# A change to a kernel

A Trainium2 kernel in raw Bass. Each change is traced through the code before it is run; then its result is given, and at the end why.

## The inputs

From the reference program:

~~~python
kernel_name = 'mk_vit_tower_d4_tok_img768_r4_85742b'
~~~

The reference program's inputs, by name, type and shape:

~~~text
x: float32 [64, 64, 64, 3]
L0_tok_W: float32 [768, 192]
L0_tok_b: float32 [192]
L0_tok_pos_emb: float32 [16, 192]
L0_attn_delay_weights: int32 [1, 192]
L0_attn_membrane_potentials: float32 [1, 192]
L0_attn_decay_constant: float32 []
L0_attn_Wq: float32 [192, 192]
L0_attn_Wk: float32 [192, 192]
L0_attn_Wv: float32 [192, 192]
L0_attn_Wo: float32 [192, 192]
L0_attn_bo: float32 [192]
L0_ffn_router_w: float32 [8, 192]
L0_ffn_router_b: float32 [8]
L0_ffn_expert_w: float32 [8, 192, 192]
L0_ffn_expert_b: float32 [8, 192]
L1_attn_Wqkv: float32 [576, 192]
L1_attn_Wproj: float32 [192, 192]
L1_attn_bproj: float32 [192]
L1_attn_s_q: float32 []
L1_attn_s_k: float32 []
L1_attn_s_v: float32 []
L1_attn_s_attn: float32 []
L1_attn_s_after: float32 []
L1_ffn_attn_q: float32 [4, 192, 768]
L1_ffn_attn_k: float32 [4, 192, 768]
L1_ffn_attn_v: float32 [4, 192, 768]
L1_ffn_attn_o: float32 [4, 768, 192]
L1_ffn_ffn_wi: float32 [4, 192, 768]
L1_ffn_ffn_wo: float32 [4, 768, 192]
L1_ffn_ln1: float32 [4, 192]
L1_ffn_ln2: float32 [4, 192]
L1_ffn_ln_f: float32 [192]
L1_ffn_rel_emb: float32 [32, 12]
L1_ffn_gate_w: float32 [2, 192, 8]
L1_ffn_moe_w1: float32 [2, 8, 192, 768]
L1_ffn_moe_w2: float32 [2, 8, 768, 192]
L2_attn_Wq: float32 [192, 192]
L2_attn_bq: float32 [192]
L2_attn_Wk: float32 [192, 192]
L2_attn_bk: float32 [192]
L2_attn_Wv: float32 [192, 192]
L2_attn_bv: float32 [192]
L2_attn_Wo: float32 [192, 192]
L2_attn_bo: float32 [192]
L2_ffn_Wr: float32 [16, 192]
L2_ffn_W1: float32 [16, 192, 768]
L2_ffn_b1: float32 [16, 768]
L2_ffn_W2: float32 [16, 768, 192]
L2_ffn_b2: float32 [16, 192]
L3_attn_wq: float32 [192, 192]
L3_attn_bq: float32 [192]
L3_attn_wk: float32 [192, 192]
L3_attn_bk: float32 [192]
L3_attn_wv: float32 [192, 192]
L3_attn_bv: float32 [192]
L3_attn_wo: float32 [192, 192]
L3_attn_bo: float32 [192]
L3_ffn_router_w: float32 [16, 192]
L3_ffn_w1: float32 [192, 3072]
L3_ffn_w2: float32 [3072, 192]
~~~

## The kernel

This version passes the check below. Parts that the changes do not touch are left out, as marked.

~~~python
from contextlib import ExitStack
import concourse.bass as bass
from concourse import mybir
import numpy as np
ALU = mybir.AluOpType
ACT = mybir.ActivationFunctionType
# ... lines 7 to 12 stand in the diff
TOK = BATCH * SEQ
NT = TOK // P
CH = 96
HALF = 512
PATCH_CHUNKS = 8
FF = 768
FC = FF // P
HEADS = 12
HPU = 3
# ... lines 22 to 27 stand in the diff
def allocate(nc, ctx):
    k = Kern()
    k.nc = nc
    def sb(name, shape, dt=F32):
        return ctx.enter_context(nc.sbuf_tensor(name, shape, dt))
    def sem(name):
        return ctx.enter_context(nc.semaphore(name))
    k.bank = [ctx.enter_context(nc.psum_tensor(f"bank{i}", [P, HALF], F32)) for i in range(8)]
    k.h = sb("h", [P, NT, DIM])
    k.z = sb("z", [P, NT, DIM])
    k.xn = sb("xn", [P, NT, DIM])
# ... lines 39 to 44 left out
    k.lnw = sb("lnw", [CH, 2])
    k.ident = sb("ident", [P, P])
# ... lines 47 to 50 left out
    k.headmask = sb("headmask", [CH, 2, 6])
    k.rope = sb("rope", [CH, 4, SEQ])
    k.before = [sb(f"before{n}", [P, n_e, n_e]) for n, n_e in enumerate((8, 16, 16))]
    k.scal = sb("scal", [P, 8])
    k.feat = sb("feat", [CH, 9, 2])
    k.bias = sb("bias", [P, DIM])
    k.logits = sb("logits", [P, NT, 16])
    k.ex = sb("ex", [P, NT, 16])
    k.cw = sb("cw", [P, NT, 16])
    k.cwT = sb("cwT", [16, TOK])
    k.bout = sb("bout", [16, DIM])
    k.rb = sb("rb", [P, 16])
    k.wr = sb("wr", [CH, 2, 16])
    k.red = sb("red", [P, 4, NT])
# ... lines 65 to 70 stand in the diff
    k.wA = sb("wA", [P, 6 * FF])
# ... lines 72 to 78 stand in the diff
        k.sems.append(s)
# ... lines 80 to 86 stand in the diff
    assert len(k.sem_range) == len(nums)
    return k
def end_phase(k):
    k.nc.all_engine_barrier(sems_to_clear=k.sem_range)
def issue_loads(sp, k, loads):
    for dst, src in loads:
        sp.dma_start(dst, src).then_inc(k.loaded, 16)
    if loads:
        sp.wait_ge(k.loaded, 16 * len(loads))
def chain(eng, sem):
    count = [0]
    def link(ins, n=1):
        count[0] += 1
        ins.then_inc(sem, 1)
        eng.wait_ge(sem, count[0])
    return link
def load_phase(k, loads):
    with k.nc.Block(no_gpsimd_drain=True) as block:
        @block.sync
# ... lines 106 to 112 stand in the diff
            for j in range(HPU):
# ... lines 114 to 119 stand in the diff
    with nc.Block(no_gpsimd_drain=True) as block:
        @block.sync
        def _(sp):
            issue_loads(sp, k, loads)
        @block.tensor
        def _(pe):
            for t in range(NT):
                for c in range(PATCH_CHUNKS):
                    mm = pe.matmul(k.bank[t][:, 0:DIM], patches[:, c, t * P:(t + 1) * P], w[:, c, :],
                                   start=(c == 0), stop=(c == PATCH_CHUNKS - 1))
                mm.then_inc(k.turned, 1)
        @block.vector
        def _(dve):
            link = chain(dve, k.dve_step)
            link(dve.tensor_tensor(pos[:], pos[:], k.bias[:], ALU.add))
            for t in range(NT):
                dve.wait_ge(k.turned, t + 1)
                dve.tensor_tensor(k.h[:, t, :], k.bank[t][:, 0:DIM], pos[:], ALU.add)
    end_phase(k)
def norm_stats(k, dve, link, src, eps, rms):
# ... lines 140 to 146 left out
    if rms:
        link(dve.tensor_tensor(k.var[:], mean, mean, ALU.mult))
        link(dve.tensor_tensor(k.var[:], k.var[:], var, ALU.add))
        dve.tensor_scalar(k.var[:], k.var[:], eps, None, ALU.add).then_inc(k.std_in, 1)
    else:
        dve.tensor_scalar(k.var[:], var, eps, None, ALU.add).then_inc(k.std_in, 1)
    dve.wait_ge(k.std_out, 1)
    link(dve.reciprocal(k.rstd[:], k.std[:]))
def norm_phase(k, src, eps, rms=False, dst=None, loads=()):
# ... lines 156 to 161 left out
    with nc.Block(no_gpsimd_drain=True) as block:
        @block.sync
        def _(sp):
            issue_loads(sp, k, loads)
        @block.scalar
        def _(act):
            act.wait_ge(k.std_in, 1)
            act.activation(k.std[:], k.var[:], ACT.Sqrt).then_inc(k.std_out, 1)
            for n in range(2):
                act.wait_ge(k.turned, 4 * (n + 1))
                if rms:
                    act.activation(out_T(0, n), bank_of(0, n), ACT.Copy, scale=k.lnw[:, 0:1])
                else:
                    act.activation(out_T(0, n), bank_of(0, n), ACT.Copy)
        @block.vector
        def _(dve):
            link = chain(dve, k.dve_step)
            norm_stats(k, dve, link, src, eps, rms)
            for t in range(NT):
                if rms:
                    ins = dve.tensor_scalar(k.xn[:, t, :], src[:, t, :], k.rstd[:, t:t + 1], None, ALU.mult)
                else:
                    ins = dve.tensor_scalar(k.xn[:, t, :], src[:, t, :], k.mv[:, t, 0:1], k.rstd[:, t:t + 1],
                                            ALU.subtract, ALU.mult)
                ins.then_inc(k.normed, 1)
            for n in range(2):
                dve.wait_ge(k.turned, 4 * (n + 1))
# ... lines 189 to 193 left out
        def _(pe):
            for t in range(NT):
                pe.wait_ge(k.normed, t + 1)
                for c in range(2):
                    mm = pe.transpose(k.bank[2 * (t // 4) + c][0:CH, (t % 4) * P:(t % 4 + 1) * P],
                                      k.xn[:, t, c * CH:(c + 1) * CH], k.ident[:])
                mm.then_inc(k.turned, 1)
    end_phase(k)
def final_norm_phase(k, eps):
    with k.nc.Block(no_gpsimd_drain=True) as block:
        @block.scalar
        def _(act):
            act.wait_ge(k.std_in, 1)
            act.activation(k.std[:], k.var[:], ACT.Sqrt).then_inc(k.std_out, 1)
        @block.vector
        def _(dve):
            link = chain(dve, k.dve_step)
            norm_stats(k, dve, link, k.z, eps, True)
            for t in range(NT):
                last = dve.scalar_tensor_tensor(k.xn[:, t, :], k.z[:, t, :], k.rstd[:, t:t + 1], k.bias[:],
                                                ALU.mult, ALU.mult)
            link(last)
            dve.tensor_tensor(k.h[:], k.h[:], k.xn[:], ALU.add)
    end_phase(k)
def attention_phase(k, units, width, dim, units_per_bank, heads_in, score, masks, value, ctx_out, prep=None,
# ... lines 219 to 228 left out
    with nc.Block(no_gpsimd_drain=True) as block:
        @block.sync
        def _(sp):
            issue_loads(sp, k, loads)
        @block.gpsimd
        def _(pool):
            if prep is not None:
                for u in range(units):
                    if u >= 3:
                        pool.wait_ge(k.scores, u - 2)
                    prep(pool, u, kmask[u % 3]).then_inc(k.masked_k, 1)
# ... lines 240 to 272 left out
        def _(act):
            for u in range(units):
                act.wait_ge(k.max_done, u + 1)
                if u >= P_RING:
                    act.wait_ge(k.p_turned, u - P_RING + 1)
                for j in range(width):
                    ins = act.activation(pbuf[u % P_RING][:, j * P:(j + 1) * P], s_bank(u)[:, j * P:(j + 1) * P],
                                         ACT.Exp, bias=k.nmax[:, u, j:j + 1], accum_out=k.rsum[:, u, j:j + 1])
                ins.then_inc(k.exp_done, 1)
        @block.vector
        def _(dve):
            link = chain(dve, k.dve_step)
            for s in range(units + 4):
# ... lines 286 to 296 left out
                if u >= 0 and u % units_per_bank == units_per_bank - 1:
                    b = u // units_per_bank
                    first = b * units_per_bank
# ... lines 300 to 305 left out
def out_projection_phase(k, tiles, chunks, rows, ctx, w, dst, bias, loads=()):
    nc = k.nc
    per_bank = min(chunks, 3)
    nb = chunks // per_bank
    def turn_bank(i, c):
        return k.bank[(i % 2) * nb + c // per_bank][0:rows, (c % per_bank) * P:(c % per_bank + 1) * P]
    with nc.Block(no_gpsimd_drain=True) as block:
        @block.sync
        def _(sp):
            issue_loads(sp, k, loads)
        @block.gpsimd
        def _(pool):
            if bias is not None:
                for t in tiles:
                    pool.tensor_tensor(dst[:, t, :], dst[:, t, :], bias[:], ALU.add).then_inc(k.pool_step, 1)
# ... lines 321 to 350 left out
        def _(dve):
            for i, t in enumerate(tiles):
                if bias is not None:
                    dve.wait_ge(k.pool_step, i + 1)
                dve.wait_ge(k.pv_done, i + 1)
                dve.tensor_tensor(dst[:, t, :], k.bank[4 + i % 2][:, 0:DIM], dst[:, t, :],
                                  ALU.add).then_inc(k.evacuated_v, 1)
# ... lines 358 to 366 left out
def narrow_heads_attention(k, qT, kT, v, maskb, ctx, loads=()):
# ... lines 368 to 379 left out
def rope_projection_phase(k, w, biases, rope, qT, kT, v, loads=()):
# ... lines 381 to 386 left out
    with nc.Block(no_gpsimd_drain=True) as block:
        @block.sync
        def _(sp):
            issue_loads(sp, k, loads)
# ... lines 391 to 422 left out
        def _(pool):
            for i, (which, m, n) in enumerate(jobs):
                pool.wait_ge(k.evacuated_v, 2 * i + 2)
                pool.tensor_tensor((qT, kT)[which][:, m, n * HALF:(n + 1) * HALF], k.tmp[i % 2][0:CH, 0, :],
                                   k.tmp[i % 2][0:CH, 1, :], ALU.add).then_inc(k.pool_step, 1)
    end_phase(k)
def delay_bits_phase(k, delays, mem):
    with k.nc.Block(no_gpsimd_drain=True) as block:
# ... lines 431 to 446 left out
def delay_phase(k, dT, loads):
    steps = (16, 8, 4, 2, 1)
    widths = (31, 23, 19, 17, 16)
    with k.nc.Block(no_gpsimd_drain=True) as block:
        @block.sync
        def _(sp):
            issue_loads(sp, k, loads)
        @block.scalar
        def _(act):
            for i in range(5):
                for c in range(2):
                    if i:
                        act.wait_ge(k.evacuated_v, 2 * (i - 1) + c + 1)
                    act.activation(k.moved[:, c, :, 0:widths[i]],
                                   k.xe[:, c, :, steps[i]:steps[i] + widths[i]], ACT.Copy,
                                   scale=k.bit[:, i, c:c + 1]).then_inc(k.evacuated_a, 1)
        @block.vector
        def _(dve):
            for i in range(5):
                for c in range(2):
                    dve.wait_ge(k.evacuated_a, 2 * i + c + 1)
                    stay = k.xe[:, c, :, 0:widths[i]]
                    out = stay if i < 4 else dT[:, c, :].rearrange("p (b s) -> p b s", s=SEQ)
                    dve.scalar_tensor_tensor(out, stay, k.nbit[:, i, c:c + 1], k.moved[:, c, :, 0:widths[i]],
                                             ALU.mult, ALU.add).then_inc(k.evacuated_v, 1)
    end_phase(k)
def l0_projection_phase(k, w, dT, qT, kT, v):
    jobs = [(which, m, n) for which in range(2) for m in range(2) for n in range(2)]
    with k.nc.Block(no_gpsimd_drain=True) as block:
        @block.tensor
        def _(pe):
            for i, (which, m, n) in enumerate(jobs):
# ... lines 479 to 481 left out
                mm.then_inc(k.turned, 1)
            for t in range(NT):
# ... lines 484 to 487 left out
                mm.then_inc(k.turned, 1)
        @block.scalar
        def _(act):
            for i, (which, m, n) in enumerate(jobs):
                if i == 4:
                    act.wait_ge(k.half_sum, 1)
                act.wait_ge(k.turned, i + 1)
                src = k.bank[i][0:CH, :]
# ... lines 496 to 498 left out
                else:
                    act.activation(kT[:, m, n * HALF:(n + 1) * HALF], src, ACT.Identity, scale=float(DIM ** -0.5),
                                   bias=k.mp[:, m:m + 1]).then_inc(k.evacuated_a, 1)
        @block.vector
        def _(dve):
# ... lines 504 to 510 left out
            dve.tensor_scalar(k.mp[:], k.mp[:], 0.1, None, ALU.mult).then_inc(k.half_sum, 1)
            for i in range(NT // 2):
                dve.wait_ge(k.turned, len(jobs) + 2 * i + 2)
                dve.tensor_copy(v[:, 2 * i:2 * i + 2, :].rearrange("p t d -> p (t d)"), k.bank[i][:, 0:2 * DIM])
    end_phase(k)
def l0_attention(k, qT, kT, v, ctx):
# ... lines 517 to 521 left out
                               kT[:, c, t * P:(t + 1) * P], start=False, stop=(j == 1 and c == 1))
        return mm
    def ctx_out(b, bank, inv):
        return (bank.rearrange("p (t d) -> p t d", t=2), ctx[:, 2 * b:2 * b + 2, :],
                inv.rearrange("p u j -> p (u j)").unsqueeze(2).broadcast_to([P, 2, DIM]))
# ... lines 527 to 533 stand in the diff
    with nc.Block(no_gpsimd_drain=True) as block:
        @block.sync
        def _(sp):
            issue_loads(sp, k, loads)
        @block.tensor
        def _(pe):
            for t in range(NT):
                for c in range(2):
# ... lines 542 to 547 stand in the diff
                    mm = pe.transpose(k.bank[1 + t // 4][0:n_e, (t % 4) * P:(t % 4 + 1) * P], cw[:, t, :],
                                      k.ident[:])
                mm.then_inc(k.turned, 1)
        @block.scalar
        def _(act):
            act.wait_ge(k.std_in, 1)
            act.activation(ex, ex, ACT.Exp).then_inc(k.std_out, 1)
            if want_T:
                act.wait_ge(k.turned, 2)
                for n in range(2):
                    act.activation(k.cwT[0:n_e, n * HALF:(n + 1) * HALF], k.bank[1 + n][0:n_e, :], ACT.Copy)
        @block.vector
        def _(dve):
            link = chain(dve, k.dve_step)
            dve.wait_ge(k.turned, 1)
# ... lines 563 to 574 left out
            a, b = (x[:].rearrange("p (t e f) -> p t e f", t=NT, f=n_e) for x in
                    (k.rank_a[:, 0:NT * n_e * n_e], k.rank_b[:, 0:NT * n_e * n_e]))
            dve.tensor_tensor(a, other, mine, ALU.is_gt)
            link(dve.tensor_tensor(b, other, mine, ALU.is_equal))
# ... lines 579 to 584 stand in the diff
            if norm != "all":
                link(dve.tensor_reduce(k.red[:, 2, :], cw, AX_X, ALU.add))
            if norm == "probs":
                link(dve.scalar_tensor_tensor(k.red[:, 2, :], k.red[:, 1, :], 1e-9, k.red[:, 2, :],
                                              ALU.mult, ALU.add))
            den = k.red[:, 1, :] if norm == "all" else k.red[:, 2, :]
# ... lines 591 to 596 stand in the diff
    with k.nc.Block(no_gpsimd_drain=True) as block:
        @block.sync
        def _(sp):
            issue_loads(sp, k, loads)
        @block.tensor
        def _(pe):
            i = 0
            for t in range(NT):
                for p in range(pairs + 1):
                    if i >= 8:
                        pe.wait_ge(k.evacuated_v, i - 7)
# ... lines 608 to 614 left out
                    mm.then_inc(k.turned, 1)
                    i += 1
        @block.vector
        def _(dve):
            link = chain(dve, k.dve_step)
            i = 0
            for t in range(NT):
                for p in range(pairs + 1):
                    dve.wait_ge(k.turned, i + 1)
                    if p == 0:
                        link(dve.tensor_tensor(k.h[:, t, :], k.bank[i % 8][:, 0:DIM], k.h[:, t, :], ALU.add))
                    else:
                        for s in range(2):
                            e = 2 * (p - 1) + s
                            link(dve.scalar_tensor_tensor(k.h[:, t, :], k.bank[i % 8][:, s * DIM:(s + 1) * DIM],
                                                          k.cw[:, t, e:e + 1], k.h[:, t, :], ALU.mult, ALU.add))
# ... lines 631 to 655 stand in the diff
    units = 2 * slots
    n_g = len(groups)
    per_bank = min(n_g, 2)
    banks = 4 * (n_g // per_bank)
# ... lines 660 to 662 left out
    def first(pe, r, u):
# ... lines 664 to 666 left out
        for m in range(FC):
            g = (r * units + u) * FC + m
            pe.wait_ge(k.hid_step, g + 1)
# ... lines 670 to 672 left out
            mm.then_inc(k.l1_done, 1)
    def second(pe, r, u):
        s = u // 2
        pe.wait_ge(k.hid_step, 4 + (r * units + u + 1) * FC)
        for t in range(4):
            for b in range(n_g // per_bank):
                i = t * (n_g // per_bank) + b
                pe.wait_ge(k.acc_step, start - 4 * per_bank + ((r * units + u) * banks + i + 1) * per_bank)
# ... lines 681 to 686 left out
                mm.then_inc(k.l2_done, 1)
    with nc.Block(no_gpsimd_drain=True) as block:
        @block.sync
        def _(sp):
            for s in range(slots):
                sp.sem_inc(k.w_loaded[s], 16)
            if rounds > 1:
                with sp.Fori(0, rounds - 1) as r:
                    for s in range(slots):
                        sp.wait_ge(k.acc_step, start + (r * units + 2 * (s + 1)) * unit_steps)
                        w1, w2, b1 = expert(2 * r + 2 + s)
                        sp.dma_start(k.w1[s][:], w1).then_inc(k.w_loaded[s], 16)
                        sp.dma_start(k.w2[s][:], w2).then_inc(k.w_loaded[s], 16)
# ... lines 700 to 705 stand in the diff
                first(pe, r, 0)
                for u in range(units):
                    if u + 1 < units:
                        first(pe, r, u + 1)
# ... lines 710 to 716 left out
        def _(act):
            act.sem_inc(k.hid_step, 4)
            def body(r):
                for u in range(units):
                    act.wait_ge(k.acc_step, (r * units + u + 1) * unit_steps)
                    for m in range(FC):
                        act.wait_ge(k.l1_done, (r * units + u) * FC + m + 1)
                        src = k.bank[(u * FC + m) % 4][:]
                        if use_b1:
                            ins = act.activation(k.hT[u % 2][:, m, :], src, func, bias=k.b1[u // 2][:, m:m + 1])
                        else:
                            ins = act.activation(k.hT[u % 2][:, m, :], src, func)
                        ins.then_inc(k.hid_step, 1)
# ... lines 730 to 735 left out
        def _(dve):
            dve.sem_inc(k.acc_step, start)
            def body(r):
                for u in range(units):
                    for t in range(4):
                        tile = 4 * (u % 2) + t
                        for b in range(n_g // per_bank):
                            i = t * (n_g // per_bank) + b
                            dve.wait_ge(k.l2_done, (r * units + u) * banks + i + 1)
                            for j in range(per_bank):
                                step = ((r * units + u) * banks + i) * per_bank + j
                                dve.wait_ge(k.acc_step, start + step - (3 if n_g == 1 else 0))
                                src = k.bank[4 + (u * banks + i) % 4][:, j * DIM:(j + 1) * DIM]
                                out = dst[:, tile, :]
                                if weighted:
                                    col = (slots * r + u // 2) * n_g + b * per_bank + j
                                    ins = dve.scalar_tensor_tensor(out, src, k.cw[:, tile, bass.ds(col, 1)], out,
                                                                   ALU.mult, ALU.add)
                                else:
                                    ins = dve.tensor_tensor(out, src, out, ALU.add)
                                ins.then_inc(k.acc_step, 1)
# ... lines 757 to 762 left out
def quant_projection_phase(k, w, qi, ki, vi, loads=()):
    jobs = [(which, m, n) for which in range(2) for m in range(2) for n in range(2)]
    total = len(jobs) + NT // 2
    def place(i):
# ... lines 767 to 771 left out
    with k.nc.Block(no_gpsimd_drain=True) as block:
        @block.sync
        def _(sp):
            issue_loads(sp, k, loads)
        @block.tensor
        def _(pe):
            for i in range(total):
                if i >= 8:
                    pe.wait_ge(k.evacuated_v, i - 7)
# ... lines 781 to 794 left out
        def _(dve):
            link = chain(dve, k.dve_step)
            link(dve.reciprocal(k.rscal[:], k.scal[:, 0:6]))
            for i in range(total):
                bank, rows, cols, col, _ = place(i)
# ... lines 800 to 809 left out
        def _(pool):
            for i in range(total):
                _, rows, cols, _, dst = place(i)
                pool.wait_ge(k.quant_a, i + 1)
                pool.tensor_scalar(dst, k.tmp[i % 2][0:rows, 1, 0:cols], -ROUND, None, ALU.add).then_inc(k.pool_step, 1)
    end_phase(k)
def quant_attention_phase(k, qi, ki, vi, ctx, loads=()):
    nc = k.nc
    units = 4 * NT
    with nc.Block(no_gpsimd_drain=True) as block:
        @block.sync
        def _(sp):
            issue_loads(sp, k, loads)
        @block.gpsimd
        def _(pool):
            for u in range(units):
                t, g = u // 4, u % 4
                h0 = HPU * (g % 2)
                if u >= 3:
                    pool.wait_ge(k.scores, u - 2)
                q = qi[:, g // 2, t * P:(t + 1) * P].unsqueeze(1).broadcast_to([CH, HPU, P])
                mask = k.headmask[:, 0, h0:h0 + HPU].unsqueeze(2).broadcast_to([CH, HPU, P])
                pool.tensor_tensor(k.kmaskb[u % 3][:], q, mask, ALU.mult).then_inc(k.masked_k, 1)
# ... lines 833 to 856 left out
        def _(act):
            act.wait_ge(k.half_sum, 1)
            for u in range(units):
                act.wait_ge(k.scores, u + 1)
                if u >= 2:
                    act.wait_ge(k.max_done, u - 1)
                act.activation(k.tmp[u % 2][:, 0, 0:HPU * P], k.bank[u % 4][:, 0:HPU * P], ACT.Copy,
                               scale=k.qscale[:, 0:1]).then_inc(k.exp_done, 1)
        @block.vector
        def _(dve):
# ... lines 867 to 875 left out
            def quantise(u):
                a, b = k.tmp[u % 2][:, 0, 0:HPU * P], k.tmp[u % 2][:, 1, 0:HPU * P]
                dve.wait_ge(k.exp_done, u + 1)
                ins = dve.scalar_tensor_tensor(b, a, k.rscal[:, C_SATTN:C_SATTN + 1], blk, ALU.mult, ALU.mult)
# ... lines 880 to 901 left out
def t5_bias_phase(k, bias16, full):
    with k.nc.Block(no_gpsimd_drain=True) as block:
# ... lines 904 to 917 left out
def t5_projection_phase(k, w, qT, kT, v, loads=()):
    jobs = [(which, m, n) for n in range(2) for which in range(2) for m in range(FC)]
    total = len(jobs) + 2 * NT
    with k.nc.Block(no_gpsimd_drain=True) as block:
        @block.sync
        def _(sp):
            issue_loads(sp, k, loads)
        @block.tensor
        def _(pe):
            for i in range(total):
                if i >= 8:
                    pe.wait_ge(k.evacuated_a if i % 2 == 0 else k.evacuated_v, (i - 8) // 2 + 1)
# ... lines 930 to 939 left out
                mm.then_inc(k.turned, 1)
        def evacuate(eng, parity, copy, done):
            for i in range(parity, total, 2):
                eng.wait_ge(k.turned, i + 1)
                if i < len(jobs):
                    which, m, n = jobs[i]
                    ins = copy((qT, kT)[which][:, m, n * HALF:(n + 1) * HALF], k.bank[i % 8][:])
                else:
                    t = (i - len(jobs)) // 2
                    ins = copy(v[:, t, parity * FF // 2:(parity + 1) * FF // 2], k.bank[i % 8][:, 0:FF // 2])
                ins.then_inc(done, 1)
        @block.scalar
        def _(act):
            evacuate(act, 0, lambda o, i: act.activation(o, i, ACT.Copy), k.evacuated_a)
        @block.vector
        def _(dve):
            evacuate(dve, 1, dve.tensor_copy, k.evacuated_v)
    end_phase(k)
def t5_attention(k, qT, kT, v, loads=()):
# ... lines 959 to 968 left out
    def masks(u):
        _, m0, odd = parts(u)
        first = 2 * m0 + odd
# ... lines 972 to 976 left out
    def ctx_out(b, bank, inv):
        t, m0 = b // 2, 3 * (b % 2)
        dst = qT[:, m0:m0 + 3, t * P:(t + 1) * P].rearrange("p m (o d) -> p o m d", o=2)
        return (bank.rearrange("p (o m d) -> p o m d", o=2, m=3), dst,
                inv.unsqueeze(3).broadcast_to([P, 2, 3, 64]))
    attention_phase(k, 4 * NT, HPU, 64, 2, None, score, masks, value, ctx_out, loads=loads)
# ... lines 983 to 992 stand in the diff
            return [(wA6, a[name][:, 0:5]), (woA, a[name][:, 5]), (k.bias[:], a[bias_name])]
        def expert_slots(w1, w2, b1, base=0):
            loads = []
            for s in range(2):
                loads += [(k.w1[s][:], w1(base + s)), (k.w2[s][:], w2(base + s))]
                if b1 is not None:
                    loads.append((k.b1[s][:], b1(base + s)))
            return loads
        with stage() as st:
            patches = tensor(st, "patches", [CH, PATCH_CHUNKS, TOK])
# ... lines 1003 to 1015 stand in the diff
            with stage() as sub:
                k.xe = tensor(sub, "xe", [CH, 2, BATCH, 3 * SEQ])
                k.moved = tensor(sub, "moved", [CH, 2, BATCH, 31])
                k.shift = tensor(sub, "shift", [CH, 2])
# ... lines 1020 to 1072 left out
        with stage() as st:
# ... lines 1074 to 1082 left out
            with nc.Fori(0, 2) as r:
                for j in range(2):
# ... lines 1085 to 1102 left out
                                             wo5, k.z, None)
                    with stage() as sub:
                        k.hT = [tensor(sub, f"t5_hT{j}{i}", [P, FC, HALF]) for i in range(2)]
                        k.rank_a = tensor(sub, f"t5_ra{j}", [P, NT * 64])
# ... lines 1107 to 1119 stand in the diff
            return store(k, out)
        for level in (2, 3):
            with stage() as st:
                qT = tensor(st, f"l{level}_qT", [CH, 2, TOK])
# ... lines 1124 to 1138 left out
            if stop <= 2 * level + 1:
                return store(k, out)
            with stage() as st:
                with stage() as sub:
# ... lines 1143 to 1162 stand in the diff
                return store(k, out)
def t5_start_phase(k):
    with k.nc.Block(no_gpsimd_drain=True) as block:
        @block.vector
        def _(dve):
            dve.tensor_copy(k.z[:], k.xn[:])
    end_phase(k)
def store(k, out):
    with k.nc.Block(no_gpsimd_drain=True) as block:
        @block.sync
        def _(sp):
            sp.dma_start(out, k.h[:]).then_inc(k.stored, 16)
            sp.wait_ge(k.stored, 16)
# ... lines 1176 to 1183 left out
def rows(v):
    v = np.asarray(v).reshape(1, -1)
    return np.repeat(v, P, axis=0)
def columns(v):
    return np.asarray(v).reshape(2, CH).T
def lay_out(i):
# ... lines 1190 to 1192 left out
    a["patches"] = x.transpose(1, 0, 2)
    a["wtok"] = i["L0_tok_W"].reshape(PATCH_CHUNKS, CH, DIM).transpose(1, 0, 2)
    a["pos"] = np.concatenate([i["L0_tok_pos_emb"]] * (P // SEQ), axis=0)
    a["btok"] = rows(i["L0_tok_b"])
# ... lines 1197 to 1202 stand in the diff
    a["headmask"] = np.stack([head, head * np.float32(0.25)], axis=1)
    pos = np.arange(SEQ, dtype=np.float32)
    inv2 = (1.0 / 10000.0 ** (np.arange(0, 16, 2, dtype=np.float32) / 16)).astype(np.float32)
    ang2 = pos[None, :] * inv2[:, None]
# ... lines 1207 to 1267 left out
    w1, w2 = i["L3_ffn_w1"][:, cols], i["L3_ffn_w2"][cols]
# ... lines 1269 to 1283 left out
~~~

## The check

Each version is built for the chip and then run in the instruction-level simulator with its race detector on. The run must end, and the outputs must be finite and agree with the reference within bounds. A version can fail by a data race, a semaphore race, a deadlock, NaN or inf, wrong values, a read of memory that it has not written, or a refusal by the build. The simulator fills memory that was never written with NaN and refuses most reads of bytes that still belong to an earlier tile.

## Change 1, to the kernel above

~~~diff
--- before.py
+++ after.py
@@ -7,6 +7,7 @@
 F32 = mybir.dt.float32
 BF16 = mybir.dt.bfloat16
 I32 = mybir.dt.int32
+U32 = mybir.dt.uint32
 AX_X = mybir.AxisListType.X
 P = 128
 BATCH, SEQ, DIM = 64, 16, 192
@@ -22,6 +23,10 @@
 BIG = 2.0 ** 100
 ROUND = 1.5 * 2.0 ** 23
 S_RING, PT_RING, O_RING, P_RING = 3, 2, 3, 3
+X_SLOTS, W_SLOTS, O_SLOTS = 3, 3, 3
+def blocks_for(n_e):
+    return (2 * TOK + n_e * (P - 1)) // P
+NB_MAX = blocks_for(16)
 C_DECAY, C_SQ, C_SK, C_SV, C_SATTN, C_SAFTER = range(6)
 class Kern:
     pass
@@ -65,6 +70,19 @@
     k.nmax = sb("nmax", [P, 32, HPU])
     k.rsum = sb("rsum", [P, 32, HPU])
     k.rinv = sb("rinv", [P, 32, HPU])
+    k.tri = sb("tri", [P, P], BF16)
+    k.onesb = sb("onesb", [P, P], BF16)
+    k.iota = sb("iota", [P, NB_MAX])
+    k.sel = sb("sel", [P, 2, NT, 16])
+    k.selb = sb("selb", [P, NT * 16], BF16)
+    k.base = sb("base", [P, NT, 16])
+    k.picked = sb("picked", [P, 2, NT, 16])
+    k.plan = sb("plan", [P, 4, 16])
+    k.place = sb("place", [P, 2, NT])
+    k.place_i = sb("place_i", [P, 2, NT], U32)
+    k.gate = sb("gate", [P, 2, NT])
+    k.owner_f = sb("owner_f", [P, NB_MAX])
+    k.owner = sb("owner", [P, NB_MAX], I32)
     k.w1 = [sb(f"w1_{s}", [CH, 2, FF]) for s in range(2)]
     k.w2 = [sb(f"w2_{s}", [P, FC, DIM]) for s in range(2)]
     k.b1 = [sb(f"b1_{s}", [P, FC]) for s in range(2)]
@@ -72,7 +90,11 @@
     names = ("loaded", "dve_step", "pool_step", "normed", "std_in", "std_out", "turned", "evacuated_a",
              "evacuated_v", "scores", "max_done", "exp_done", "p_turned", "pt_copied", "pv_done", "o_copied",
              "masked_k", "l1_done", "hid_step", "l2_done", "acc_step", "w_free0", "w_free1",
-             "w_loaded0", "w_loaded1", "half_sum", "quant_a", "stored")
+             "w_loaded0", "w_loaded1", "half_sum", "quant_a", "stored", "sent", "owner_known",
+             "rows_turned", "rows_copied", "counted", "chosen")
+    names += tuple(f"x_loaded{i}" for i in range(X_SLOTS))
+    names += tuple(f"w1_loaded{i}" for i in range(W_SLOTS)) + tuple(f"w2_loaded{i}" for i in range(W_SLOTS))
+    names += tuple(f"row_in{t}" for t in range(NT)) + tuple(f"back{o}" for o in range(O_SLOTS))
     k.sems = []
     for n in names:
         s = sem(n)
@@ -80,7 +102,11 @@
     (k.loaded, k.dve_step, k.pool_step, k.normed, k.std_in, k.std_out, k.turned, k.evacuated_a,
      k.evacuated_v, k.scores, k.max_done, k.exp_done, k.p_turned, k.pt_copied, k.pv_done, k.o_copied,
      k.masked_k, k.l1_done, k.hid_step, k.l2_done, k.acc_step, w_free0, w_free1,
-     w_loaded0, w_loaded1, k.half_sum, k.quant_a, k.stored) = k.sems
+     w_loaded0, w_loaded1, k.half_sum, k.quant_a, k.stored, k.sent, k.owner_known,
+     k.rows_turned, k.rows_copied, k.counted, k.chosen, *rest) = k.sems
+    k.x_loaded, rest = rest[:X_SLOTS], rest[X_SLOTS:]
+    k.w1_loaded, k.w2_loaded, rest = rest[:W_SLOTS], rest[W_SLOTS:2 * W_SLOTS], rest[2 * W_SLOTS:]
+    k.row_in, k.back = rest[:NT], rest[NT:]
     k.w_free, k.w_loaded = [w_free0, w_free1], [w_loaded0, w_loaded1]
     nums = [s.num for s in k.sems]
     k.sem_range = range(min(nums), max(nums) + 1)
@@ -106,7 +132,7 @@
         def _(sp):
             issue_loads(sp, k, loads)
     end_phase(k)
-def masks_phase(k, causal01):
+def masks_phase(k, causal01, tri01, zero):
     with k.nc.Block(no_gpsimd_drain=True) as block:
         @block.vector
         def _(dve):
@@ -114,6 +140,15 @@
                 dve.tensor_scalar(k.maskb[:, j, :], k.blk[:, j, :], -1.0, BIG, ALU.add, ALU.mult)
                 dve.tensor_scalar(k.causalb[:, j, :], causal01[:], -1.0, BIG, ALU.add, ALU.mult)
             dve.tensor_copy(k.identb[:], k.ident[:])
+            dve.tensor_copy(k.tri[:], tri01[:])
+            dve.memset(k.onesb[:], 1.0)
+            dve.memset(zero[:], 0.0).then_inc(k.dve_step, 1)
+        @block.sync
+        def _(sp):
+            sp.wait_ge(k.dve_step, 1)
+            sp.dma_start(k.rows_in.rearrange("(b p) d -> p b d", p=P),
+                         zero[:].unsqueeze(1).broadcast_to([P, NB_MAX, DIM])).then_inc(k.stored, 16)
+            sp.wait_ge(k.stored, 16)
     end_phase(k)
 def embed_phase(k, patches, w, pos, loads):
     nc = k.nc
@@ -527,7 +562,7 @@
     attention_phase(k, NT // 2, 2, DIM, 1, None, score,
                     lambda u: [k.maskb[:, 0:2, :].rearrange("p j q -> p (j q)")],
                     lambda u, j: v[:, 2 * u + j, :], ctx_out)
-def router_phase(k, n_e, top, norm, before, has_bias, want_T, loads=()):
+def router_phase(k, n_e, top, norm, before, has_bias, want_T, loads=(), sparse=False):
     nc = k.nc
     lg, ex = k.logits[:, :, 0:n_e], k.ex[:, :, 0:n_e]
     cw = k.cw[:, :, 0:n_e]
@@ -542,6 +577,17 @@
                     mm = pe.matmul(k.bank[0][:, t * n_e:(t + 1) * n_e], k.xT[:, c, t * P:(t + 1) * P],
                                    k.wr[:, c, 0:n_e], start=(c == 0), stop=(c == 1))
             mm.then_inc(k.turned, 1)
+            if sparse:
+                pe.wait_ge(k.chosen, 1)
+                for t in range(NT):
+                    mm = pe.matmul(k.bank[4][:, 0:n_e], k.onesb[:], k.selb[:, t * n_e:(t + 1) * n_e],
+                                   start=(t == 0), stop=(t == NT - 1))
+                mm.then_inc(k.counted, 1)
+                width = NT * n_e
+                for s in range(NT):
+                    mm = pe.matmul(k.bank[3][:, s * n_e:width], (k.onesb if s else k.tri)[:],
+                                   k.selb[:, 0:width - s * n_e], start=(s == 0), stop=(s == NT - 1))
+                mm.then_inc(k.counted, 1)
             if want_T:
                 pe.wait_ge(k.normed, 1)
                 for t in range(NT):
@@ -579,6 +625,12 @@
             link(dve.tensor_tensor(b, b, earlier, ALU.mult))
             link(dve.tensor_tensor(a, a, b, ALU.add))
             link(dve.tensor_reduce(cw, a, AX_X, ALU.add))
+            if sparse:
+                dve.tensor_scalar(k.selb[:, 0:NT * n_e].rearrange("p (t e) -> p t e", e=n_e), cw, float(top), None,
+                                  ALU.is_lt).then_inc(k.chosen, 1)
+                for c in range(2):
+                    link(dve.tensor_scalar(k.sel[:, c, :, 0:n_e], cw, float(c), None, ALU.is_equal))
+                plan_blocks(k, dve, link, n_e, before)
             dve.wait_ge(k.std_out, 1)
             link(dve.tensor_reduce(k.red[:, 1, :], ex, AX_X, ALU.add))
             link(dve.scalar_tensor_tensor(cw, cw, float(top), ex, ALU.is_lt, ALU.mult))
@@ -591,6 +643,178 @@
             link(dve.reciprocal(k.red[:, 3, :], den))
             dve.tensor_tensor(cw, cw, k.red[:, 3, :].unsqueeze(2).broadcast_to([P, NT, n_e]),
                               ALU.mult).then_inc(k.normed, 1)
+            if sparse:
+                dve.wait_ge(k.normed, 1)
+                for c in range(2):
+                    link(dve.tensor_tensor(k.picked[:, c, :, 0:n_e], k.sel[:, c, :, 0:n_e], cw, ALU.mult))
+                    link(dve.tensor_reduce(k.gate[:, c, :], k.picked[:, c, :, 0:n_e], AX_X, ALU.add))
+    end_phase(k)
+def plan_blocks(k, dve, link, n_e, before):
+    nb = blocks_for(n_e)
+    used, first, end = (k.plan[:, i, 0:n_e] for i in range(3))
+    dve.wait_ge(k.counted, 1)
+    link(dve.tensor_scalar(used, k.bank[4][:, 0:n_e], 1.0 / P, (P - 1.0) / (2 * P), ALU.mult, ALU.add))
+    link(dve.tensor_scalar(used, used, ROUND, None, ALU.add))
+    link(dve.tensor_scalar(used, used, -ROUND, None, ALU.add))
+    square = k.rank_a[:, 0:n_e * n_e].rearrange("p (e f) -> p e f", f=n_e)
+    link(dve.tensor_tensor(square, used.unsqueeze(1).broadcast_to([P, n_e, n_e]), before[:], ALU.mult))
+    link(dve.tensor_reduce(first, square, AX_X, ALU.add))
+    dve.wait_ge(k.counted, 2)
+    base = k.base[:, :, 0:n_e]
+    link(dve.scalar_tensor_tensor(base, first.unsqueeze(1).broadcast_to([P, NT, n_e]), float(P),
+                                  k.bank[3][:, 0:NT * n_e].rearrange("p (t e) -> p t e", e=n_e), ALU.mult, ALU.add))
+    for c in range(2):
+        link(dve.tensor_tensor(k.picked[:, c, :, 0:n_e], k.sel[:, c, :, 0:n_e], base, ALU.mult))
+        link(dve.tensor_reduce(k.place[:, c, :], k.picked[:, c, :, 0:n_e], AX_X, ALU.add))
+    link(dve.tensor_copy(k.place_i[:], k.place[:]))
+    link(dve.tensor_tensor(end, first, used, ALU.add))
+    passed = k.rank_b[:, 0:nb * n_e].rearrange("p (b e) -> p b e", e=n_e)
+    link(dve.tensor_tensor(passed, end.unsqueeze(1).broadcast_to([P, nb, n_e]),
+                           k.iota[:, 0:nb].unsqueeze(2).broadcast_to([P, nb, n_e]), ALU.is_le))
+    link(dve.tensor_reduce(k.owner_f[:, 0:nb], passed, AX_X, ALU.add))
+    link(dve.tensor_scalar(k.owner[:, 0:nb], k.owner_f[:, 0:nb], float(n_e - 1), None, ALU.min))
+def send_rows(pool, k):
+    for c in range(2):
+        for t in range(NT):
+            pool.indirect_dma_start(k.rows_in, bass.IndirectOffsetOnAxis(ap=k.place_i[:, c, t:t + 1], axis=0),
+                                    k.xn[:, t, :], None).then_inc(k.sent, 16)
+    pool.wait_ge(k.sent, 16 * 2 * NT)
+def expert_blocks_phase(k, n_e, func, dst, expert, use_b1=False, send=False, bias=False):
+    nc = k.nc
+    nb = blocks_for(n_e)
+    extra = 1 if send else 0
+    with nc.Block(no_gpsimd_drain=True) as block:
+        @block.sync
+        def _(sp):
+            for b in range(nb):
+                s, x = b % W_SLOTS, b % X_SLOTS
+                e = sp.value_load(k.owner[0:1, b:b + 1], min_val=0, max_val=n_e - 1)
+                w1, w2, b1 = expert(e)
+                if b >= W_SLOTS:
+                    sp.wait_ge(k.l1_done, 2 * (b - W_SLOTS + 1))
+                    if use_b1:
+                        sp.wait_ge(k.hid_step, b - W_SLOTS + 1)
+                sp.dma_start(k.ew1[s][:], w1).then_inc(k.w1_loaded[s], 16)
+                if use_b1:
+                    sp.dma_start(k.eb1[s][:], b1).then_inc(k.w1_loaded[s], 16)
+                if send and b == 0:
+                    sp.wait_ge(k.owner_known, 1)
+                if b >= X_SLOTS:
+                    sp.wait_ge(k.rows_turned, b - X_SLOTS + 1)
+                sp.dma_start(k.xg[x][:], k.rows_in[b * P:(b + 1) * P, :]).then_inc(k.x_loaded[x], 16)
+                if b >= W_SLOTS:
+                    sp.wait_ge(k.l2_done, b - W_SLOTS + 1)
+                sp.dma_start(k.ew2[s][:], w2).then_inc(k.w2_loaded[s], 16)
+        @block.gpsimd
+        def _(pool):
+            if send:
+                send_rows(pool, k)
+                pool.sem_inc(k.owner_known, 1)
+            for b in range(nb):
+                pool.wait_ge(k.evacuated_v, b + 1)
+                pool.dma_start(k.rows_out[b * P:(b + 1) * P, :], k.og[b % O_SLOTS][:]).then_inc(k.back[b % O_SLOTS], 16)
+            for o in range(O_SLOTS):
+                pool.wait_ge(k.back[o], 16 * len(range(o, nb, O_SLOTS)))
+            for t in range(NT):
+                for c in range(2):
+                    pool.indirect_dma_start(k.gg[:, t, c, :], None, k.rows_out,
+                                            bass.IndirectOffsetOnAxis(ap=k.place_i[:, c, t:t + 1], axis=0)
+                                            ).then_inc(k.row_in[t], 16)
+        @block.tensor
+        def _(pe):
+            def turn(b):
+                pe.wait_ge(k.x_loaded[b % X_SLOTS], 16 * (b // X_SLOTS + 1))
+                if b >= 2:
+                    pe.wait_ge(k.rows_copied, b - 1)
+                for c in range(2):
+                    mm = pe.transpose(k.bank[b % 2][0:CH, c * P:(c + 1) * P],
+                                      k.xg[b % X_SLOTS][:, c * CH:(c + 1) * CH], k.ident[:])
+                mm.then_inc(k.rows_turned, 1)
+            def first(b):
+                s = b % W_SLOTS
+                pe.wait_ge(k.rows_copied, b + 1)
+                pe.wait_ge(k.w1_loaded[s], (32 if use_b1 else 16) * (b // W_SLOTS + 1))
+                if b >= 2:
+                    pe.wait_ge(k.hid_step, b - 1)
+                for m in range(FC):
+                    for c in range(2):
+                        mm = pe.matmul(k.bank[2 + 2 * (b % 2) + m // 4][:, (m % 4) * P:(m % 4 + 1) * P],
+                                       k.ew1[s][:, c, m * P:(m + 1) * P], k.xgT[b % 2][:, c, :],
+                                       start=(c == 0), stop=(c == 1))
+                    if m in (3, FC - 1):
+                        mm.then_inc(k.l1_done, 1)
+            def second(b):
+                s = b % W_SLOTS
+                pe.wait_ge(k.hid_step, b + 1)
+                pe.wait_ge(k.w2_loaded[s], 16 * (b // W_SLOTS + 1))
+                if b >= 2:
+                    pe.wait_ge(k.evacuated_v, b - 1)
+                for m in range(FC):
+                    mm = pe.matmul(k.bank[6 + b % 2][:, 0:DIM], k.hg[b % 2][:, m, :], k.ew2[s][:, m, :],
+                                   start=(m == 0), stop=(m == FC - 1))
+                mm.then_inc(k.l2_done, 1)
+            if bias:
+                for t in range(NT):
+                    if t >= 2:
+                        pe.wait_ge(k.acc_step, t - 1)
+                    pe.matmul(k.bank[6 + t % 2][:, 0:DIM], k.cwT[0:n_e, t * P:(t + 1) * P], k.bout[0:n_e, :],
+                              start=True, stop=True).then_inc(k.turned, 1)
+                pe.wait_ge(k.acc_step, NT)
+            turn(0)
+            for b in range(nb + 1):
+                if b < nb:
+                    first(b)
+                if b + 1 < nb:
+                    turn(b + 1)
+                if b >= 1:
+                    second(b - 1)
+        @block.scalar
+        def _(act):
+            for b in range(nb):
+                src = [k.bank[2 + 2 * (b % 2) + i] for i in range(2)]
+                act.wait_ge(k.l1_done, 2 * b + 1)
+                if b >= 2:
+                    act.wait_ge(k.l2_done, b - 1)
+                if use_b1:
+                    for m in range(FC):
+                        if m == 4:
+                            act.wait_ge(k.l1_done, 2 * b + 2)
+                        ins = act.activation(k.hg[b % 2][:, m, :], src[m // 4][:, (m % 4) * P:(m % 4 + 1) * P], func,
+                                             bias=k.eb1[b % W_SLOTS][:, m:m + 1])
+                else:
+                    act.activation(k.hg[b % 2][:, 0:4, :].rearrange("p m q -> p (m q)"), src[0][:], func)
+                    act.wait_ge(k.l1_done, 2 * b + 2)
+                    ins = act.activation(k.hg[b % 2][:, 4:FC, :].rearrange("p m q -> p (m q)"), src[1][:, 0:2 * P], func)
+                ins.then_inc(k.hid_step, 1)
+        @block.vector
+        def _(dve):
+            link = chain(dve, k.dve_step)
+            if bias:
+                link(dve.tensor_tensor(dst[:], dst[:], k.xn[:], ALU.add))
+                for t in range(NT):
+                    dve.wait_ge(k.turned, t + 1)
+                    dve.tensor_tensor(dst[:, t, :], k.bank[6 + t % 2][:, 0:DIM], dst[:, t, :],
+                                      ALU.add).then_inc(k.acc_step, 1)
+            for b in range(nb + 1):
+                if b < nb:
+                    dve.wait_ge(k.rows_turned, b + 1)
+                    if b >= 2:
+                        dve.wait_ge(k.l1_done, 2 * (b - 1))
+                    dve.tensor_copy(k.xgT[b % 2][:].rearrange("p c q -> p (c q)"),
+                                    k.bank[b % 2][0:CH, 0:2 * P]).then_inc(k.rows_copied, 1)
+                if b >= 1:
+                    o = b - 1
+                    dve.wait_ge(k.l2_done, o + 1)
+                    if o >= O_SLOTS:
+                        dve.wait_ge(k.back[o % O_SLOTS], 16 * (o // O_SLOTS))
+                    dve.tensor_copy(k.og[o % O_SLOTS][:], k.bank[6 + o % 2][:, 0:DIM]).then_inc(k.evacuated_v, 1)
+            if bias:
+                dve.wait_ge(k.acc_step, NT)
+            for t in range(NT):
+                dve.wait_ge(k.row_in[t], 32)
+                for c in range(2):
+                    link(dve.scalar_tensor_tensor(dst[:, t, :], k.gg[:, t, c, :], k.gate[:, c, t:t + 1], dst[:, t, :],
+                                                  ALU.mult, ALU.add))
     end_phase(k)
 def linear_experts_phase(k, w, n_e, loads=()):
     pairs = n_e // 2
@@ -631,25 +855,8 @@
                     dve.sem_inc(k.evacuated_v, 1)
                     i += 1
     end_phase(k)
-def bias_experts_phase(k, n_e, add_xn, loads=()):
-    with k.nc.Block(no_gpsimd_drain=True) as block:
-        @block.sync
-        def _(sp):
-            issue_loads(sp, k, loads)
-        @block.tensor
-        def _(pe):
-            for t in range(NT):
-                pe.matmul(k.bank[t][:, 0:DIM], k.cwT[0:n_e, t * P:(t + 1) * P], k.bout[0:n_e, :],
-                          start=True, stop=True).then_inc(k.turned, 1)
-        @block.vector
-        def _(dve):
-            link = chain(dve, k.dve_step)
-            link(dve.tensor_tensor(k.h[:], k.h[:], k.xn[:], ALU.add))
-            for t in range(NT):
-                dve.wait_ge(k.turned, t + 1)
-                dve.tensor_tensor(k.h[:, t, :], k.bank[t][:, 0:DIM], k.h[:, t, :], ALU.add)
-    end_phase(k)
-def hidden_phase(k, n_e, func, dst, expert, groups=((0, 1, 2, 3, 4, 5),), weighted=True, use_b1=False, loads=()):
+def hidden_phase(k, n_e, func, dst, expert, groups=((0, 1, 2, 3, 4, 5),), weighted=True, use_b1=False, loads=(),
+                 send=False):
     nc = k.nc
     slots = min(2, n_e)
     rounds = n_e // slots
@@ -700,6 +907,10 @@
                         if use_b1:
                             sp.dma_start(k.b1[s][:], b1).then_inc(k.w_loaded[s], 16)
             issue_loads(sp, k, loads)
+        @block.gpsimd
+        def _(pool):
+            if send:
+                send_rows(pool, k)
         @block.tensor
         def _(pe):
             def body(r):
@@ -983,10 +1194,21 @@
 def build(nc, a, out, stop=99):
     with ExitStack() as ctx:
         k = allocate(nc, ctx)
+        k.rows_in = nc.dram_tensor("rows_in", (NB_MAX * P, DIM), F32, kind="Internal").ap()
+        k.rows_out = nc.dram_tensor("rows_out", (NB_MAX * P, DIM), F32, kind="Internal").ap()
         def stage():
             return ExitStack()
         def tensor(stack, name, shape, dt=F32):
             return stack.enter_context(nc.sbuf_tensor(name, shape, dt))
+        def block_buffers(stack, name):
+            k.xg = [tensor(stack, f"{name}_xg{i}", [P, DIM]) for i in range(X_SLOTS)]
+            k.xgT = [tensor(stack, f"{name}_xgT{i}", [CH, 2, P]) for i in range(2)]
+            k.hg = [tensor(stack, f"{name}_hg{i}", [P, FC, P]) for i in range(2)]
+            k.og = [tensor(stack, f"{name}_og{i}", [P, DIM]) for i in range(O_SLOTS)]
+            k.gg = tensor(stack, f"{name}_gg", [P, NT, 2, DIM])
+            k.ew1 = [tensor(stack, f"{name}_ew1{i}", [CH, 2, FF]) for i in range(W_SLOTS)]
+            k.ew2 = [tensor(stack, f"{name}_ew2{i}", [P, FC, DIM]) for i in range(W_SLOTS)]
+            k.eb1 = [tensor(stack, f"{name}_eb1{i}", [P, FC]) for i in range(W_SLOTS)]
         wA6 = k.wA[0:CH, 0:5 * 2 * DIM].rearrange("p (w c n) -> p w c n", w=5, c=2)
         woA = k.wA[0:CH, 5 * 2 * DIM:6 * 2 * DIM].rearrange("p (c n) -> p c n", c=2)
         def attention_loads(name, bias_name):
@@ -1003,13 +1225,15 @@
             wtok = tensor(st, "wtok", [CH, PATCH_CHUNKS, DIM])
             pos = tensor(st, "pos", [P, DIM])
             causal01 = tensor(st, "causal01", [P, P])
+            tri01 = tensor(st, "tri01", [P, P])
+            zero = tensor(st, "zero", [P, DIM])
             load_phase(k, [(patches[:], a["patches"]), (wtok[:], a["wtok"]), (pos[:], a["pos"]),
                            (k.bias[:], a["btok"]), (k.ident[:], a["ident"]), (k.blk[:], a["blk"]),
-                           (causal01[:], a["causal"]), (k.headmask[:], a["headmask"]), (k.rope[:], a["rope"]),
+                           (causal01[:], a["causal"]), (tri01[:], a["tri"]), (k.iota[:], a["iota"]), (k.headmask[:], a["headmask"]), (k.rope[:], a["rope"]),
                            (k.before[0][:], a["before8"]), (k.before[1][:], a["before16"]),
                            (k.before[2][:], a["before16p"]), (k.scal[:], a["scal"]), (k.feat[:], a["feat"]),
                            (k.wr[:, :, 0:8], a["l0_wr"]), (k.rb[:, 0:8], a["l0_rb"])])
-            masks_phase(k, causal01)
+            masks_phase(k, causal01, tri01, zero)
             embed_phase(k, patches, wtok, pos, [(wA6[:, 0:3], a["l0_w"][:, 0:3]), (woA, a["l0_w"][:, 3])])
         with stage() as st:
             dT = tensor(st, "dT", [CH, 2, TOK])
@@ -1107,13 +1331,14 @@
                         k.rank_b = tensor(sub, f"t5_rb{j}", [P, NT * 64])
                         norm_phase(k, k.z, 1e-6, rms=True,
                                    loads=[(k.wr[:, :, 0:8], a["t5_gate"][r])] if j == 1 else [])
-                        hidden_phase(k, 1, ACT.Relu, k.z, None, weighted=False)
                         if j == 1:
-                            router_phase(k, 8, 2, "top", k.before[0], False, False,
-                                         loads=expert_slots(lambda e: a["t5_moe1"][r * 8 + e],
-                                                            lambda e: a["t5_moe2"][r * 8 + e], None))
-                            hidden_phase(k, 8, ACT.Gelu, k.z,
-                                         lambda e: (a["t5_moe1"][r * 8 + e], a["t5_moe2"][r * 8 + e], None))
+                            router_phase(k, 8, 2, "top", k.before[0], False, False, sparse=True)
+                        hidden_phase(k, 1, ACT.Relu, k.z, None, weighted=False, send=(j == 1))
+                    if j == 1:
+                        with stage() as sub:
+                            block_buffers(sub, f"t5_{j}")
+                            expert_blocks_phase(k, 8, ACT.Gelu, k.z,
+                                                lambda e: (a["t5_moe1"][r * 8 + e], a["t5_moe2"][r * 8 + e], None))
             load_phase(k, [(k.bias[:], a["t5_lnf"])])
             final_norm_phase(k, 1e-6)
         if stop <= 4:
@@ -1143,20 +1368,18 @@
                     k.rank_a = tensor(sub, f"rank_a{level}", [P, NT * 256])
                     k.rank_b = tensor(sub, f"rank_b{level}", [P, NT * 256])
                     if level == 2:
-                        norm_phase(k, k.h, 1e-5,
-                                   loads=expert_slots(lambda e: a["l2_w1"][e], lambda e: a["l2_w2"][e],
-                                                      lambda e: a["l2_b1"][e]))
-                        router_phase(k, 16, 2, "all", k.before[1], False, True)
+                        norm_phase(k, k.h, 1e-5)
+                        router_phase(k, 16, 2, "all", k.before[1], False, True, sparse=True)
                     else:
                         norm_phase(k, k.h, 1e-5,
                                    loads=expert_slots(lambda e: a["l3_w1"][e], lambda e: a["l3_w2"][e], None))
                         router_phase(k, 16, 8, "top", k.before[2], False, False)
-                k.hT = [tensor(st, f"l{level}_hT{i}", [P, FC, HALF]) for i in range(2)]
                 if level == 2:
-                    bias_experts_phase(k, 16, True)
-                    hidden_phase(k, 16, ACT.Gelu, k.h, lambda e: (a["l2_w1"][e], a["l2_w2"][e], a["l2_b1"][e]),
-                                 use_b1=True)
+                    block_buffers(st, "l2")
+                    expert_blocks_phase(k, 16, ACT.Gelu, k.h, lambda e: (a["l2_w1"][e], a["l2_w2"][e], a["l2_b1"][e]),
+                                        use_b1=True, send=True, bias=True)
                 else:
+                    k.hT = [tensor(st, f"l{level}_hT{i}", [P, FC, HALF]) for i in range(2)]
                     hidden_phase(k, 4, ACT.Gelu_apprx_tanh, k.h, lambda e: (a["l3_w1"][e], a["l3_w2"][e], None),
                                  groups=((0,), (1,), (2, 3), (4, 5)))
             if level == 3 or stop <= 2 * level + 2:
@@ -1197,6 +1420,8 @@
     n = np.arange(P)
     same = (n[:, None] // SEQ == n[None, :] // SEQ)
     a["ident"] = np.eye(P, dtype=np.float32)
+    a["tri"] = (n[:, None] < n[None, :]).astype(np.float32)
+    a["iota"] = rows(np.arange(NB_MAX, dtype=np.float32))
     a["blk"] = np.repeat(same.astype(np.float32)[:, None, :], HPU, axis=1)
     a["causal"] = (same & (n[None, :] <= n[:, None])).astype(np.float32)
     head = (np.arange(CH)[:, None] // 16 == np.arange(6)[None, :]).astype(np.float32)
~~~

### Trace

1. The diff in order.
   - Header: U32, three slot counts, `blocks_for`, `NB_MAX`.
   - `allocate`: tri/onesb/iota/sel/selb/base/picked/plan/place/place_i/gate/owner tensors and 26 semaphores.
   - `masks_phase`: fills tri and onesb, and zeroes DRAM `rows_in`.
   - `router_phase(sparse)`: matmuls into banks 4 and 3, the plan, the gates.
   - New `plan_blocks`, `send_rows` and `expert_blocks_phase` (banks 0-7).
   - `bias_experts_phase` removed.
   - `hidden_phase` gains a gpsimd block with `send`.
   - `build`: DRAM tensors, block buffers, tri/iota loads, T5 router moved ahead of the dense FFN, T5 and level 2 routed through blocks.
   - `lay_out`: tri and iota.

2. Sizes. `blocks_for(8)` = (2048+1016)//128 = 23 and `blocks_for(16)` = 4080//128 = 31. Is every expert's rounded-up block count covered? The sum of ceil(c/128) is at most (2048 + n_e*127)/128, so yes. `passed` needs 184 or 496 floats of `rank_b`, which has 512 or 2048. Semaphores number 34+3+6+8+3 = 54, below the 256 on the core, of which some are reserved. Block buffers take 57416 bytes per partition; the T5 stage around them is left out, so no total can be formed.

3. `masks_phase`. Does the SP DMA read `zero` early? `dve.memset(zero[:], 0.0).then_inc(k.dve_step, 1)` precedes `sp.wait_ge(k.dve_step, 1)`, and SP waits for `stored` at 16. All 31 blocks of `rows_in` are therefore finite before use. tri01 and iota are in the load list and `lay_out`.

4. Router counts. `selb` is written before `chosen`. Bank 4 sums eight tiles, n_e columns, in one group. In bank 3, s=0 writes all NT*n_e columns with tri (p<q); s=1 adds tile t-1's total to tile t; s=7 adds tile 0's to tile 7. That is an exclusive prefix, at most 128 columns, in one bank. DVE reads bank 4 after `counted` 1 while PE fills bank 3, and reads bank 3 after `counted` 2; the transposes use banks 1 and 2. No bank is shared.

5. Plan arithmetic. With count 128, 1+127/256 rounds to 1. With 129, 1.0078+0.4961 = 1.5039 rounds to 2. With 0 it gives 0. `first` uses `before`, the same earlier-index table as the tie-break, reduced over the last axis. `end <= b` counts finished experts, clamped to n_e-1. `sel` is linked before `cw` is overwritten, and the gates follow `normed` 1. The placement closes as correct.

6. DRAM rows. Can SP read `rows_in` during the scatter? At level 2, `sp.wait_ge(k.owner_known, 1)` at b=0 follows the pool's wait for `sent` at 256. In T5 the same wait ends `hidden_phase` before its barrier. `rows_out` is gathered only after `back` reaches its full multiples: for nb=31, 11, 10 and 10 stores; for 23, 8, 8 and 7. Each `row_in[t]` gets two DMAs and waits for the full 32. Unused rows hold zeros or older finite rows. The scatters name distinct rows, since every selected pair has its own place.

7. Block pipeline rings.
   - b=0: `turn(0)` waits `x_loaded[0]` at 16; DVE copies to xgT[0]; `first(0)` waits `rows_copied` 1 and `w1_loaded[0]` at 16 or 32; ACT waits `l1_done` 1, then 2; `second(0)` waits `hid_step` 1.
   - b=3: SP waits `l1_done` 2 for w1 slot 0, `rows_turned` 1 for xg, `l2_done` 1 for w2. `hid_step` 1 guards eb1. DVE waits `l1_done` 4 before xgT[1]. ACT waits `l2_done` 2 before hg[1]. og[0] waits `back[0]` at 16.
   - b=30: bank 0 waits `rows_copied` 29, banks 2/3 wait `hid_step` 29, bank 6 waits `evacuated_v` 29.

   Each slot has one load pair in flight, and both increments are awaited.

8. Is there a cycle? SP at b=3 needs `second(0)`, which PE reaches in iteration 1 after `turn(2)`; x2 was already issued. At b=4 it needs `second(1)`, in iteration 2 after `turn(3)`; x3 is issued before w2(3). DVE iteration b copies block b before evacuating b-1, and PE runs `first(b)` before `second(b-1)`. At the last trip only `second(nb-1)` remains. No cycle.

9. Bias part, replacing the removed phase. PE alternates banks 6 and 7 with `acc_step` t-1, then waits for NT. `link` orders `dst + xn` before the tile adds, and DVE waits for `acc_step` NT before the final gates. Each m group finishes c=0 and c=1 before the next m starts, so the bit clearing by a start matmul that the Trainium skill describes (PSUM) spoils no open sum.

10. T5 reorder. The router reads `xT` from the norm, and the dense FFN changes only `z`. `xn` is not rewritten before `send_rows`. The removed `expert_slots` loads served only the old expert path.

11. What data does a T5 expert receive? The norm is called with `rms=True`. DVE writes `k.xn` by `tensor_scalar(k.xn[:, t, :], src[:, t, :], k.rstd[:, t:t + 1], None, ALU.mult)`: only z*rstd. The gain enters at evacuation: `act.activation(out_T(0, n), bank_of(0, n), ACT.Copy, scale=k.lnw[:, 0:1])`. The old expert path therefore consumed the transposed input with the per-feature T5 gain.

12. The new path runs `send_rows` from `k.xn[:, t, :]`, then `pe.transpose(... k.xg ...)`, then `dve.tensor_copy(k.xgT...)`. Is `lnw` applied in between? Neither `turn`, that copy, nor `first` names it, and the diff does not fold it into `t5_moe1` in `lay_out`. The expert thus computes w1(z*rstd) instead of w1(z*rstd*lnw). The dense FFN and the router still use the gained input.

13. Does level 2 have the same gap? Its norm uses the non-rms branch, where ACT copies with no scale, so `xn` and `xT` agree. The gap concerns T5's j=1 layer in both Fori trips. The values of `lnw` are left out; the loss vanishes only if every gain is one.

14. Weighing. Orders, banks, rings and counts close. The riskiest synchronisation, the scatter into `rows_in` before the SP reads, is closed by `sent` and `owner_known` or the barrier. The missing `lnw` factor holds on every schedule and yields finite, altered expert outputs that reach `h` through `z`. Forecast: wrong values, with a real chance of passing if the drawn gains are all ones.

Verdict before the run: it gives wrong values (chance of passing: 39 in 100).

### Result

The version failed with a semaphore race.

~~~text
SemaphoreRace: Pool (I-6804) drains, which waits for semaphore $128 sent to reach 512, the software DGE's count for the DMAs it queued on it, but the semaphore is at 256 after being decremented or cleared without a dma_reset: on hardware Pool is still waiting (dma_reset the semaphore before clearing it).
~~~

## Trying a fix

The message says that Pool, draining, expects `sent` at 512 while it holds 256. `send_rows` queues 2 * NT = 16 indirect DMAs of 16 each: 256 per call. The T5 loop `nc.Fori(0, 2)` calls it once a trip. Trip one reaches 256 and `end_phase` clears `sem_range`, but the software DGE keeps its count. Trip two raises that count to 512 and the cleared semaphore only to 256, so the drain likely sits in the barrier that ends trip two's `hidden_phase`. Change 1 put Pool DMAs on semaphores that `end_phase` clears; `back` and `row_in` in `expert_blocks_phase` have the same slip. A repair has to reset the DGE's counts after these DMAs land and before the clear. `end_phase` covers all three families; a barrier is put first, because Pool itself never waits for `row_in`.

~~~diff
--- before.py
+++ after.py
@@ -33,4 +33,5 @@
 def allocate(nc, ctx):
     k = Kern()
+    k.pool_dmas = False
     k.nc = nc
     def sb(name, shape, dt=F32):
@@ -114,4 +115,8 @@
     return k
 def end_phase(k):
+    if k.pool_dmas:
+        k.nc.all_engine_barrier()
+        k.nc.gpsimd.dma_reset(k.sem_range)
+        k.pool_dmas = False
     k.nc.all_engine_barrier(sems_to_clear=k.sem_range)
 def issue_loads(sp, k, loads):
@@ -675,4 +680,5 @@
     link(dve.tensor_scalar(k.owner[:, 0:nb], k.owner_f[:, 0:nb], float(n_e - 1), None, ALU.min))
 def send_rows(pool, k):
+    k.pool_dmas = True
     for c in range(2):
         for t in range(NT):
@@ -682,4 +688,5 @@
 def expert_blocks_phase(k, n_e, func, dst, expert, use_b1=False, send=False, bias=False):
     nc = k.nc
+    k.pool_dmas = True
     nb = blocks_for(n_e)
     extra = 1 if send else 0
~~~

Each phase with Pool DMAs now ends with a barrier, a reset of the counts, and the clearing barrier, so every later phase starts both counts at zero, in both Fori trips and at level 2. The risks are the form that `dma_reset` accepts, since no printed line calls it, and the missing `lnw` gain of trace steps 11 and 12, which the race may have hidden and which shows unless the gains are ones. Chance of passing: 56 in 100.

The patched version gave wrong values.

~~~text
output 0 (64, 16, 192): relative error 1.190e-01 (under 2e-2 is asked for); farthest at (16, 8, 55): 9.66574764251709 for -1.6052582263946533
~~~

### A second try, on top of the first

The first fault is gone: the run now ends, and the wrong values that the race hid show. The relative error is 1.190e-01 against the bound of 2e-2. The likely cause is the gap of trace steps 11 and 12. With `rms=True`, DVE writes `k.xn` as z times `k.rstd`, and `k.lnw` enters only where ACT evacuates `out_T(0, n)`; the other half is likely treated alike in left-out lines. `send_rows` scatters `k.xn`, and the block pipeline turns and copies it, so each T5 expert gets rows without the gain. The repair has to scale `k.xgT` by `k.lnw`, one column per half, in T5's call only. After the transpose the features lie on the partitions, so the evacuation can take the gain as a per-partition scalar; `k.xn` itself must stay unscaled, since PE transposes it for `xT`.

~~~diff
--- before.py
+++ after.py
@@ -686,5 +686,5 @@
                                     k.xn[:, t, :], None).then_inc(k.sent, 16)
     pool.wait_ge(k.sent, 16 * 2 * NT)
-def expert_blocks_phase(k, n_e, func, dst, expert, use_b1=False, send=False, bias=False):
+def expert_blocks_phase(k, n_e, func, dst, expert, use_b1=False, send=False, bias=False, gain=False):
     nc = k.nc
     k.pool_dmas = True
@@ -808,6 +808,12 @@
                     if b >= 2:
                         dve.wait_ge(k.l1_done, 2 * (b - 1))
-                    dve.tensor_copy(k.xgT[b % 2][:].rearrange("p c q -> p (c q)"),
-                                    k.bank[b % 2][0:CH, 0:2 * P]).then_inc(k.rows_copied, 1)
+                    if gain:
+                        for c in range(2):
+                            ins = dve.tensor_scalar(k.xgT[b % 2][:, c, :], k.bank[b % 2][0:CH, c * P:(c + 1) * P],
+                                                    k.lnw[:, c:c + 1], None, ALU.mult)
+                    else:
+                        ins = dve.tensor_copy(k.xgT[b % 2][:].rearrange("p c q -> p (c q)"),
+                                              k.bank[b % 2][0:CH, 0:2 * P])
+                    ins.then_inc(k.rows_copied, 1)
                 if b >= 1:
                     o = b - 1
@@ -1346,5 +1352,6 @@
                             block_buffers(sub, f"t5_{j}")
                             expert_blocks_phase(k, 8, ACT.Gelu, k.z,
-                                                lambda e: (a["t5_moe1"][r * 8 + e], a["t5_moe2"][r * 8 + e], None))
+                                                lambda e: (a["t5_moe1"][r * 8 + e], a["t5_moe2"][r * 8 + e], None),
+                                                gain=True)
             load_phase(k, [(k.bias[:], a["t5_lnf"])])
             final_norm_phase(k, 1e-6)
~~~

Each T5 expert should again compute on z times `k.rstd` times `k.lnw`, as before the change. `k.lnw` is [CH, 2], which fits the two halves, and no printed load between the norm and the expert phase rewrites it. The two scaled writes share the one increment of `rows_copied`, on the later of them, so the waits keep their counts. The risk is a further difference in the plan or the left-out lines that adds to the error. Chance of passing: 77 in 100.

The patched version passed the check.

The pass bears out both causes: with the counts reset, the missing gain alone was left. The patched version was not run on a chip. The two patches together cure both faults. The added barrier is more than `hidden_phase` needs, since `send_rows` already waits for `sent`; T5 also gives up its single `xgT` copy for two scaled ones. That the other half was scaled alike rested on left-out lines, and the drain's place was only inferred from the two counts in the message.

## Why change 1 failed

Two rules decide the case. The first comes from the message: the software DGE keeps its own count for a semaphore of Pool DMAs, and clearing or decrementing the semaphore leaves that count standing, so where Pool DMAs use the semaphore again, the message asks for a `dma_reset` before the clear. As the message says that "on hardware Pool is still waiting", a chip would hang. Before the change, the printed code issued DMAs from `sync` alone.

The second is plain arithmetic: a factor applied while a tensor is evacuated is absent from the tensor that was read. The old T5 experts took the evacuated, scaled copy; the rows scattered from `xn` were taken before the gain. No order of the engines could restore it.

The trace in hindsight. What step 6 says of the scatter and the gather holds within a phase, but it stops at the barrier. Step 14 went wrong where it says that "Orders, banks, rings and counts close": the software DGE's count does not close when `end_phase` clears `sent`. No step followed `sent`, `back` and `row_in` through `end_phase` and into the second trip of `nc.Fori(0, 2)`.

Steps 11 and 12 found a real second fault, which the race hid: once the counts were reset, the values were wrong, and scaling the expert rows by `lnw` made the patched version pass. Step 14's forecast of wrong values was therefore right for that fault, though the race stopped the run first. Its reserve that the gains might all be one did not hold, since the loss would then have vanished.

To carry over. When a change adds DMAs issued from Pool to a kernel that clears or decrements their semaphores, check for a `dma_reset` after the last of them has landed and before the clear or decrement. Then follow each such semaphore through its second use, comparing its value with the software DGE's running count. When a consumer moves to an earlier copy of its data, list every factor applied between the two copies.
